# A change to a kernel

A Trainium2 kernel in Tile for eight cores. Each change is traced through the code before it is run; then its result is given, and at the end why.

## The inputs

From the reference program:

~~~python
kernel_name = 'mk_seq_postln_d1_jaxref_r8_2254fb'
~~~

The reference program's inputs, by name, type and shape, before any split over the cores:

~~~text
L0_attn_x: bfloat16 [2, 1024, 128]
L0_attn_in_w: bfloat16 [128, 512]
L0_attn_conv_w: bfloat16 [256, 1, 4]
L0_attn_conv_b: bfloat16 [256]
L0_attn_x_proj_w: bfloat16 [256, 96]
L0_attn_dt_w: bfloat16 [64, 256]
L0_attn_dt_b: bfloat16 [256]
L0_attn_A_log: bfloat16 [256, 16]
L0_attn_D: bfloat16 [256]
L0_attn_out_w: bfloat16 [256, 128]
L0_attn_norm_w: bfloat16 [128]
L0_ffn_centroids: bfloat16 [8, 128]
L0_ffn_ln_g: bfloat16 [8, 128]
L0_ffn_ln_b: bfloat16 [8, 128]
L0_ffn_w1: bfloat16 [8, 128, 512]
L0_ffn_b1: bfloat16 [8, 512]
L0_ffn_w2: bfloat16 [8, 512, 128]
L0_ffn_b2: bfloat16 [8, 128]
~~~

## The kernel

This version passes the check below.

~~~python
import math
import concourse.bass as bass
from concourse import mybir
AF = mybir.ActivationFunctionType
ALU = mybir.AluOpType
GROUP = [list(range(8))]
EPS = 1e-5
NEG = -1e30
def input_shard_spec():
    return {
        "L0_attn_x": ("core_a", None, None),
        "L0_attn_dt_w": (None, "core_b"),
        "L0_attn_dt_b": ("core_b",),
        "L0_attn_A_log": ("core_b", "hbm"),
        "L0_attn_D": ("core_b",),
    }
def kernel(tc, ins, outs):
    nc = tc.nc
    ctx = []
    def enter(cm):
        v = cm.__enter__()
        ctx.append(cm)
        return v
    try:
        body(tc, nc, ins, outs, enter)
    finally:
        for cm in reversed(ctx):
            cm.__exit__(None, None, None)
def body(tc, nc, ins, outs, enter):
    bf, fh, f32 = mybir.dt.bfloat16, mybir.dt.float16, mybir.dt.float32
    I = lambda n: ins["L0_attn_" + n]
    F = lambda n: ins["L0_ffn_" + n]
    out = outs[0]
    V, G, S, T = nc.vector, nc.gpsimd, nc.scalar, nc.tensor
    cst = enter(tc.sbuf_pool(name="cst", bufs=1))
    wk = enter(tc.sbuf_pool(name="wk", bufs=2))
    pA = enter(tc.psum_pool(name="pA", bufs=4))
    pB = enter(tc.psum_pool(name="pB", bufs=2))
    pY = enter(tc.psum_pool(name="pY", bufs=1))
    pO = enter(tc.psum_pool(name="pO", bufs=1))
    dr = enter(tc.tile_pool(name="dr", bufs=1, space=bass.MemoryType.DRAM))
    def C(name, shape, dt=f32):
        return cst.tile(shape, dt, name=name)
    def PA(shape=(128, 512), dt=f32):
        return pA.tile(list(shape), dt, name="a", tag="a")
    xq = C("xq", [128, 8, 128], bf)
    yr = [C(f"yr{c}", [128, 8, 64], bf) for c in range(2)]
    ev = [C(f"ev{c}", [128, 8, 128], bf) for c in range(2)]
    cc = enter(tc.collective(replica_groups=GROUP, shared_outs=[xq[:], yr[0][:], yr[1][:], ev[0][:], ev[1][:]], sems=5))
    enter(tc.manual_schedule())
    def a2a(dst, src, sem):
        i = cc.remote_dma_broadcast_einops(dst[:], src, remote_sem=cc.sems[sem], rearrange="R p S f -> S p R f")
        cc.wait_inc(cc.sems[sem], i, acquire=[dst[:]])
    xr = [C(f"xr{c}", [128, 4, 128], bf) for c in range(2)]
    xsrc = I("x")[0].rearrange("(c p a) d -> c p a d", c=2, a=4)
    win = C("win", [128, 512], bf)
    cvb = C("cvb", [128, 256, 4], bf)
    nw = C("nw", [128, 1], bf)
    cb = C("cb", [128, 2], bf)
    xpw = C("xpw", [128, 2, 96], bf)
    dtw = C("dtw", [64, 128], bf)
    dtb = C("dtb", [1, 128], bf)
    alog = C("alog", [128, 8], bf)
    xs = C("xs", [128, 8, 128], bf)
    outw = C("outw", [128, 2, 128], bf)
    w1 = C("w1", [128, 8, 512], bf)
    w2 = C("w2", [128, 8, 4, 128], bf)
    glc = C("glc", [24, 128], bf)
    b1x = C("b1x", [33, 512], bf)
    b2 = C("b2", [8, 128], bf)
    Dv = C("Dv", [128, 1], bf)
    ld = nc.sync.dma_start
    ld(out=xr[0][:], in_=xsrc[0])
    ld(out=win[:], in_=I("in_w")[:, :])
    ld(out=cvb[:].rearrange("p d k -> p (d k)"), in_=I("conv_w")[:, :, :].rearrange("d o k -> o (d k)").to_broadcast([128, 1024]))
    S.dma_start(out=nw[:], in_=I("norm_w")[:].unsqueeze(1))
    ld(out=xpw[:], in_=I("x_proj_w")[:, :].rearrange("(k p) j -> p k j", k=2))
    ld(out=dtw[:], in_=I("dt_w")[:, :])
    ld(out=xr[1][:], in_=xsrc[1])
    ld(out=cb[:], in_=I("conv_b")[:].rearrange("(k p) -> p k", k=2))
    ld(out=dtb[:], in_=I("dt_b")[:].unsqueeze(0))
    ld(out=alog[:], in_=I("A_log")[:, :])
    ld(out=glc[16:24, :], in_=F("centroids")[:, :])
    ld(out=w1[:], in_=F("w1")[:, :, :].rearrange("e d f -> d e f"))
    ld(out=outw[:], in_=I("out_w")[:, :].rearrange("(h p) d -> p h d", h=2))
    ld(out=Dv[:], in_=I("D")[:].unsqueeze(1))
    ld(out=xs[:].rearrange("p s d -> p (s d)"), in_=I("x")[0].rearrange("(p s) d -> p (s d)", s=8))
    ld(out=b2[:], in_=F("b2")[:, :])
    ld(out=w2[:].rearrange("p e k d -> p e (k d)"), in_=F("w2")[:, :, :].rearrange("e (p k) d -> p e (k d)", k=4))
    S.preload_act_table_set("silu_and_others")
    zz = C("zz", [128, 512], bf)
    V.memset(zz[:], 0.0)
    id32 = C("id32", [128, 128], f32)
    G.memset(id32[:], 0.0)
    G.affine_select(out=id32[:], in_=id32[:], compare_op=ALU.not_equal, fill=1.0, base=0,
                    pattern=[[-1, 128]], channel_multiplier=1)
    ones = C("ones", [1, 512], fh)
    pw = C("pw", [128, 4], f32)
    hT = C("hT", [128, 1027], fh)
    kc = C("kc", [128, 4], f32)
    V.memset(pw[:], -0.5)
    V.memset(hT[:, 0:3], 0.0)
    V.memset(kc[:, 0:1], EPS * EPS)
    V.memset(kc[:, 1:2], EPS)
    V.memset(kc[:, 2:3], math.log(2.0))
    V.memset(kc[:, 3:4], 1.0)
    idb = C("idb", [128, 128], bf)
    idh = C("idh", [128, 128], fh)
    rhx = C("rhx", [128, 144], bf)
    V.tensor_copy(idh[:], id32[:])
    V.tensor_copy(idb[:], id32[:])
    def fill(n, pool=None):
        w = PA()
        for i in range(n):
            T.matmul(w[:], lhsT=zz[:, 0:128], rhs=zz[:], start=True, stop=True)
    V.memset(b1x[:], 0.0)
    fill(4)
    dve_pid = V.partition_id()
    dhV, nhV = (dve_pid // 2) % 2, dve_pid % 2
    sp_pid = nc.sync.partition_id()
    nhS = sp_pid % 2
    wc = C("wc", [128, 4, 256], fh)
    cb32 = C("cb32", [128, 2])
    nw32 = C("nw32", [128, 1])
    wres = C("wres", [128, 128], fh)
    Dd = C("Dd", [128, 128], fh)
    An = C("An", [128, 8])
    u = C("u", [128, 2, 1024], fh)
    uf = u[:].rearrange("p k t -> p (k t)")
    sres = C("sres", [128, 2, 512], f32)
    BT = C("BT", [128, 8, 8], fh)
    duT = C("duT", [128, 8, 128], fh)
    dlt = C("dlt", [128, 1024], f32)
    st = [C(f"st{n}", [128, 1024], bf) for n in range(8)]
    Cbc = [C(f"Cbc{c}", [128, 8, 512], fh) for c in range(2)]
    fr = [dict() for _ in range(2)]
    def stats(c):
        ssq = wk.tile([128, 4], f32, name="ssq")
        junk = wk.tile([128, 2, 128], f32, name="junk")
        junk2 = wk.tile([128, 2, 128], f32, name="junk2")
        for a in range(2):
            S.activation(junk[:, a, :], xr[c][:, a, :], AF.Square, accum_out=ssq[:, a:a + 1])
        for a in range(2, 4):
            V.scalar_tensor_tensor(out=junk2[:, a - 2, :], in0=xr[c][:, a, :], scalar=1.0, in1=xr[c][:, a, :],
                                   op0=ALU.mult, op1=ALU.mult, accum_out=ssq[:, a:a + 1])
        fr[c]["ssq"] = ssq
    def rfac(c):
        ssq = fr[c]["ssq"]
        ms = wk.tile([128, 4], f32, name="ms")
        G.tensor_scalar(out=ms[:], in0=ssq[:], scalar1=1.0 / 128, scalar2=EPS, op0=ALU.mult, op1=ALU.add)
        rr = wk.tile([128, 4], fh, name="rr")
        G.tensor_tensor(out=rr[:], in0=ms[:], in1=pw[:], op=ALU.pow)
        fr[c]["rr"] = rr
    def trans(c):
        tp = PA((128, 4, 128), bf)
        for a in range(4):
            T.transpose(tp[:, a, :], xr[c][:, a, :], idb[:])
        xt = wk.tile([128, 4, 128], fh, name="xt")
        S.copy(xt[:], tp[:])
        fr[c]["xt"] = xt
    def rbc(c):
        rb = PA((128, 4, 128))
        for a in range(4):
            T.matmul(rb[:, a, :], lhsT=fr[c]["rr"][:, a:a + 1].to_broadcast([128, 128]), rhs=idh[:], start=True, stop=True)
        V.tensor_tensor(out=hT[:, 3 + c * 512:3 + (c + 1) * 512].rearrange("d (p a) -> d a p", a=4),
                        in0=fr[c]["xt"][:], in1=rb[:], op=ALU.mult)
    def conv_mm(c, m, ks):
        if ks[0] == 0:
            fr[c]["up", m] = PA()
        up = fr[c]["up", m]
        for k in ks:
            T.matmul(up[:], lhsT=wc[:, k, m * 128:(m + 1) * 128], rhs=hT[:, c * 512 + k:c * 512 + k + 512],
                     start=(k == 0), stop=(k == 3))
    def conv_act(c, m):
        S.activation(u[:, m, c * 512:(c + 1) * 512], fr[c]["up", m][:], AF.Silu, bias=cb32[:, m:m + 1])
    def conv(c, m):
        conv_mm(c, m, range(4))
        conv_act(c, m)
    def res_mm(c):
        rp = PA()
        T.matmul(rp[:], lhsT=wres[:], rhs=hT[:, 3 + c * 512:3 + (c + 1) * 512], start=True, stop=True)
        fr[c]["rp"] = rp
    def res_act(c):
        S.activation(sres[:, c, :], fr[c]["rp"][:], AF.Silu)
    pj = [dict() for _ in range(2)]
    wdt = C("wdt", [128, 2, 128], fh)
    def prep_dt():
        xpt = PA((64, 2, 128), bf)
        for k in range(2):
            T.transpose(xpt[:, k, :], xpw[:, k, 0:64], idb[:])
        xT = C("xpT", [64, 2, 128], bf)
        S.copy(xT[:], xpt[:])
        fr[0]["xpT"] = xT
    def prep_wdt():
        xT = fr[0]["xpT"]
        wp = PA((128, 2, 128))
        for k in range(2):
            T.matmul(wp[:, k, :], lhsT=xT[:, k, :], rhs=dtw[:], start=True, stop=True)
        V.tensor_copy(wdt[:], wp[:])
    def proj_b(c):
        pb = PA((128, 4, 16))
        for t in range(4):
            for k in range(2):
                T.matmul(pb[:, t, :], lhsT=u[:, k, c * 512 + t * 128:c * 512 + (t + 1) * 128], rhs=xpw[:, k, 64:80],
                         start=(k == 0), stop=(k == 1))
        V.tensor_copy(BT[:, 4 * c:4 * c + 4, :], pb[:, :, bass.ds(nhV * 8, 8)])
    def proj_c(c, eng):
        sl = slice(c * 512, (c + 1) * 512)
        pc = PA((16, 512))
        for k in range(2):
            T.matmul(pc[:], lhsT=xpw[:, k, 80:96], rhs=u[:, k, sl], start=(k == 0), stop=(k == 1))
        cs = wk.tile([16, 512], fh, name="cs")
        if eng is V:
            V.tensor_copy(cs[:], pc[:])
        else:
            S.copy(cs[:], pc[:])
        scr = dr.tile([16, 512], fh, name=f"scr{c}")
        nc.sync.dma_start(out=scr[:], in_=cs[:])
        for hf in range(2):
            nc.sync.dma_start(out=Cbc[c][:, 4 * hf:4 * hf + 4, :],
                              in_=scr[bass.ds(nhS * 8 + 4 * hf, 4), :].unsqueeze(0).to_broadcast([128, 4, 512]))
    def proj_x(c, eng):
        px = PA()
        T.matmul(px[:], lhsT=dtb[:], rhs=ones[:], start=True, stop=False)
        for k in range(2):
            T.matmul(px[:], lhsT=wdt[:, k, :], rhs=u[:, k, c * 512:(c + 1) * 512], start=False, stop=(k == 1))
        ab = wk.tile([128, 512], f32, name="ab")
        if eng is V:
            V.tensor_scalar(out=ab[:].bitcast(mybir.dt.uint32), in0=px[:].bitcast(mybir.dt.uint32), scalar1=0x7FFFFFFF, scalar2=None, op0=ALU.bitwise_and)
        else:
            S.activation(ab[:], px[:], AF.Abs)
        pj[c]["px"], pj[c]["ab"] = px, ab
    def splus(c):
        px, ab = pj[c]["px"], pj[c]["ab"]
        ex = wk.tile([128, 512], f32, name="ex")
        S.activation(ex[:], ab[:], AF.Exp, scale=-1.0)
        ln = wk.tile([128, 512], f32, name="ln")
        S.activation(ln[:], ex[:], AF.Ln, bias=1.0)
        pj[c]["px"], pj[c]["ln"] = px, ln
    def delta(c):
        sl = slice(c * 512, (c + 1) * 512)
        V.scalar_tensor_tensor(out=dlt[:, sl], in0=pj[c]["px"][:], scalar=0.0, in1=pj[c]["ln"][:], op0=ALU.max, op1=ALU.add)
        du = wk.tile([128, 512], fh, name="du")
        V.tensor_tensor(out=du[:], in0=dlt[:, sl], in1=uo[:, sl], op=ALU.mult)
        pj[c]["du"] = du
    def dutr(c):
        du = pj[c]["du"]
        pt = PA((128, 4, 128), fh)
        for t in range(4):
            T.transpose(pt[:, t, :], du[:, t * 128:(t + 1) * 128], idh[:])
        V.tensor_copy(duT[:, 4 * c:4 * c + 4, :], pt[:])
    uo = C("uo", [128, 1024], fh)
    def uown(c):
        V.tensor_copy(uo[:, c * 512:(c + 1) * 512], uf[:, bass.ds(dhV * 1024 + c * 512, 512)])
    dgs = {}
    def diag(c, n):
        d = wk.tile([128, 4, 128], fh, name="dg", bufs=8)
        G.affine_select(out=d[:], in_=BT[:, 4 * c:4 * c + 4, n].unsqueeze(2).to_broadcast([128, 4, 128]),
                        compare_op=ALU.is_equal, fill=0.0, base=0, pattern=[[0, 4], [-1, 128]], channel_multiplier=1)
        dgs[c, n] = d
    dAs, bds = {}, {}
    def expA(c, n):
        d = wk.tile([128, 512], f32, name="dA", bufs=9)
        S.activation(d[:], dlt[:, c * 512:(c + 1) * 512], AF.Exp, scale=An[:, n:n + 1])
        dAs[c, n] = d
    def bdm(c, n):
        bd = pB.tile([128, 512], f32, name="bd")
        for t in range(4):
            T.matmul(bd[:, t * 128:(t + 1) * 128], lhsT=duT[:, 4 * c + t, :], rhs=dgs[c, n][:, t, :], start=True, stop=True)
        bds[c, n] = bd
    def scan(c, n):
        V.tensor_tensor_scan(out=st[n][:, c * 512:(c + 1) * 512], data0=dAs[c, n][:], data1=bds[c, n][:],
                             initial=(0.0 if c == 0 else st[n][:, 511:512]), op0=ALU.mult, op1=ALU.add)
    ys = [None, None]
    def cmul(c, n, eng):
        sc = wk.tile([128, 512], bf, name="sc", bufs=6)
        eng.tensor_tensor(out=sc[:], in0=st[n][:, c * 512:(c + 1) * 512], in1=Cbc[c][:, n, :], op=ALU.mult)
        scs[c, n] = sc
    def ymm(c, n):
        if n == 0:
            ys[c] = pY.tile([128, 512], f32, name="y")
        T.matmul(ys[c][:], lhsT=idb[:], rhs=scs.pop((c, n))[:], start=(n == 0), stop=(n == 7))
    scs = {}
    def ymd(c):
        T.matmul(ys[c][:], lhsT=Dd[:], rhs=uo[:, c * 512:(c + 1) * 512], start=False, stop=False)
    def gate(c):
        yg = wk.tile([128, 8, 64], bf, name="yg")
        V.tensor_tensor(out=yg[:], in0=ys[c][:].rearrange("d (j s) -> d s j", s=8),
                        in1=sres[:, c, :].rearrange("d (j s) -> d s j", s=8), op=ALU.mult)
        a2a(yr[c], yg[:], 1 + c)
    MB = C("MB", [128, 2, 512], bf)
    glT = C("glT", [128, 24])
    iot = C("iot", [128, 8], mybir.dt.uint32)
    LM = C("LM", [128, 8, 128], bf)
    CE = C("CE", [33, 8, 32], bf)
    ohs = [C(f"oh{c}", [128, 4, 32], bf) for c in range(2)]
    owx = C("owx", [128, 2, 144], bf)
    xqT = C("xqT", [128, 2, 128], bf)
    avg = C("avg", [128, 128], f32)
    def consts_late():
        G.iota(iot[:], pattern=[[1, 8]], base=0, channel_multiplier=0)
        G.memset(CE[0:32], 1.0)
        G.affine_select(out=CE[0:32], in_=CE[0:32], compare_op=ALU.is_equal, fill=0.0, base=0,
                        pattern=[[-1, 8], [1, 32]], channel_multiplier=0)
        G.affine_select(out=CE[0:32], in_=CE[0:32], compare_op=ALU.is_equal, fill=0.0, base=0,
                        pattern=[[0, 8], [-1, 32]], channel_multiplier=1)
        G.memset(CE[32:33], NEG)
        G.affine_select(out=CE[32:33], in_=CE[32:33], compare_op=ALU.not_equal, fill=0.0, base=0,
                        pattern=[[-1, 8], [1, 32]], channel_multiplier=0)
        for o in ohs:
            G.memset(o[:], 0.0)
        G.memset(avg[:], 1.0 / 128)
    def loads_pool():
        G.dma_start(out=glc[0:8, :], in_=F("ln_g")[:, :])
        G.dma_start(out=glc[8:16, :], in_=F("ln_b")[:, :])
        G.dma_start(out=b1x[0:8, :], in_=F("b1")[:, :])
    def prep_gl():
        gp = PA((128, 24), bf)
        T.transpose(gp[:], glc[:], idb[0:24, 0:24])
        V.tensor_copy(glT[:], gp[:])
    def lmask():
        lf = LM[:].rearrange("p e c -> p (e c)")
        for g in range(2):
            V.tensor_copy(lf[:, 516 * g:516 * g + 484:161], glT[:, 8 + 4 * g:12 + 4 * g])
    def mb_mm(g, js):
        if js[0] < 0:
            pj[0]["mb", g] = PA()
        mp = pj[0]["mb", g]
        for j in js:
            if j < 0:
                T.matmul(mp[:], lhsT=CE[:, 4 * g:4 * g + 4, :], rhs=b1x[:], start=True, stop=False)
            else:
                T.matmul(mp[:], lhsT=LM[:, 4 * g + j, :], rhs=w1[:, 4 * g + j, :], start=False, stop=(j == 3))
    def mb_act(g, eng):
        (V.tensor_copy if eng is V else S.copy)(MB[:, g, :], pj[0]["mb", g][:])
    pa = {}
    def prep_aff1():
        mp = PA((128, 8))
        T.matmul(mp[:], lhsT=avg[:], rhs=glT[:, 16:24], start=True, stop=True)
        ot = PA((128, 2, 128), bf)
        for h in range(2):
            T.transpose(ot[:, h, :], outw[:, h, :], idb[:])
        pa["mp"], pa["ot"] = mp, ot
    def prep_affv():
        c2 = C("c2", [128, 8])
        V.tensor_tensor(out=c2[:], in0=glT[:, 16:24], in1=pa["mp"][:], op=ALU.subtract)
        pa["c2"] = c2
    def prep_affo():
        oT = C("oT", [128, 2, 128])
        S.copy(oT[:], pa["ot"][:])
        pa["oT"] = oT
        G.tensor_scalar(out=rhx[:, 0:128], in0=id32[:], scalar1=2.0, scalar2=1.0, op0=ALU.mult, op1=ALU.mult)
        G.tensor_copy(owx[:, :, 0:128], outw[:])
    def prep_aff2():
        oc = PA((128, 2, 8))
        for h in range(2):
            T.matmul(oc[:, h, :], lhsT=pa["oT"][:, h, :], rhs=pa["c2"][:], start=True, stop=True)
        pa["oc"] = oc
    def prep_aff3():
        c2, oc = pa["c2"], pa["oc"]
        V.tensor_copy(owx[:, :, 128:136], oc[:])
        V.tensor_scalar(out=rhx[:, 128:136], in0=c2[:], scalar1=2.0, scalar2=None, op0=ALU.mult)
        V.scalar_tensor_tensor(out=rhx[:, 136:144], in0=c2[:], scalar=2.0, in1=rhx[:, 128:136], op0=ALU.mult, op1=ALU.subtract)
        V.tensor_tensor(out=owx[:, :, 136:144], in0=oc[:], in1=owx[:, :, 128:136], op=ALU.subtract)
    def prep_x():
        xp = PA((128, 2, 128), bf)
        for b in range(2):
            T.transpose(xp[:, b, :], xq[:, 4 * b, :], idb[:])
        pa["xp"] = xp
    def prep_xa():
        S.copy(xqT[:], pa["xp"][:])
    def tail(c):
        po = pO.tile([128, 144], f32, name="po")
        for q in range(5):
            for b in range(2):
                ob = po[64 * b:64 * b + 64, :]
                if q == 0:
                    T.matmul(ob, lhsT=xqT[:, b, 64 * c:64 * c + 64], rhs=rhx[:], start=True, stop=False)
                else:
                    T.matmul(ob, lhsT=yr[c][:, 4 * b + q - 1, :], rhs=owx[:, (q - 1) // 2, :], start=False, stop=(q == 4))
        yield 0
        bs = wk.tile([128, 6], f32, name="bs")
        V.bn_stats(out=bs[:], in_=po[:, 0:128])
        mv = wk.tile([128, 2], f32, name="mv")
        V.bn_aggr(out=mv[:], in_=bs[:])
        rs = wk.tile([128, 4], f32, name="rs")
        S.activation(rs[:, 0:1], mv[:, 1:2], AF.Ln, scale=1.0 + EPS, bias=kc[:, 0:1])
        S.activation(rs[:, 1:2], rs[:, 0:1], AF.Exp, scale=-0.5)
        S.activation(rs[:, 2:3], mv[:, 1:2], AF.Ln, bias=kc[:, 1:2])
        S.activation(rs[:, 3:4], rs[:, 2:3], AF.Exp, scale=-0.5, bias=kc[:, 2:3])
        af = wk.tile([128, 8], f32, name="af")
        V.tensor_copy(af[:], po[:, 128:136])
        V.tensor_tensor(out=af[:], in0=af[:], in1=po[:, 136:144], op=ALU.add)
        mx = wk.tile([128, 8], f32, name="mx")
        V.max(out=mx[:], in_=af[:])
        yield 1
        xn = wk.tile([128, 128], bf, name="xn")
        V.tensor_scalar(out=xn[:], in0=po[:, 0:128], scalar1=mv[:, 0:1], scalar2=rs[:, 1:2], op0=ALU.subtract, op1=ALU.mult)
        ix = wk.tile([128, 8], mybir.dt.uint32, name="ix")
        V.max_index(out=ix[:], in_max=mx[:], in_values=af[:])
        oh = ohs[c]
        V.tensor_tensor(out=oh[:, :, 0:8], in0=iot[:].unsqueeze(1).to_broadcast([128, 4, 8]),
                        in1=ix[:, 0:1].unsqueeze(1).to_broadcast([128, 4, 8]), op=ALU.is_equal)
        tp = PA((128, 128), bf)
        T.transpose(tp[:], xn[:], idb[:])
        xnT = wk.tile([128, 128], bf, name="xnT")
        yield 2
        S.copy(xnT[:], tp[:])
        hs = {}
        def zexp(es, zs, dve):
            for e, zp in zip(es, zs):
                for k in range(4):
                    T.matmul(zp[:, k, :], lhsT=w1[:, e, k::4], rhs=xe[:, e, :], start=(k == 0), stop=False)
            for k in range(4):
                for e, zp in zip(es, zs):
                    j = e % 4
                    T.matmul(zp[:, k, :], lhsT=MB[32 * j:32 * j + 32, e // 4, k::4], rhs=ohT[32 * j:32 * j + 32, :],
                             start=False, stop=(k == 3))
            for e, zp in zip(es, zs):
                h = wk.tile([128, 4, 128], bf, name="h", bufs=9)
                if e in dve:
                    V.tensor_scalar(out=h[:], in0=zp[:], scalar1=0.0, scalar2=None, op0=ALU.max)
                else:
                    S.activation(h[:], zp[:], AF.Relu)
                hs[e] = h
        def second(e):
            for k in range(4):
                T.matmul(fp, lhsT=hs[e][:, k, :], rhs=w2[:, e, k, :], start=False, stop=(e == 7 and k == 3))
        xe = wk.tile([128, 8, 128], bf, name="xe")
        for e in range(8):
            if c == 0:
                G.tensor_scalar(out=xe[:, e, :], in0=xnT[:], scalar1=glT[:, e:e + 1], scalar2=1.0, op0=ALU.mult, op1=ALU.mult)
            else:
                V.tensor_scalar(out=xe[:, e, :], in0=xnT[:], scalar1=glT[:, e:e + 1], scalar2=None, op0=ALU.mult)
        to = PA((128, 128), bf)
        T.transpose(to[:], oh[:].rearrange("p a b -> p (a b)"), idb[:])
        ohT = wk.tile([128, 128], bf, name="ohT")
        S.copy(ohT[:], to[:])
        if c == 0:
            zexp(range(0, 4), [PA((128, 4, 128)) for _ in range(4)], ())
            yield 25
        al = wk.tile([128, 4], f32, name="al")
        V.tensor_scalar(out=al[:, 0:1], in0=mx[:, 0:1], scalar1=rs[:, 3:4], scalar2=-160.0, op0=ALU.mult, op1=ALU.max)
        S.activation(al[:, 1:2], al[:, 0:1], AF.Exp, scale=-0.5)
        x2 = wk.tile([128, 128], f32, name="x2")
        V.tensor_scalar(out=x2[:], in0=po[:, 0:128], scalar1=mv[:, 0:1], scalar2=rs[:, 3:4], op0=ALU.subtract, op1=ALU.mult)
        yield 3
        if c == 1:
            zexp(range(0, 4), [PA((128, 4, 128)) for _ in range(4)], (1, 3))
        yield 4
        alp = wk.tile([128, 2], f32, name="alp")
        V.tensor_scalar(out=alp[:, 0:1], in0=al[:, 1:2], scalar1=1.0, scalar2=None, op0=ALU.add)
        V.reciprocal(alp[:, 1:2], alp[:, 0:1])
        fp = pY.tile([128, 512], f32, name="y")[:, 0:128]
        zexp(range(4, 8), [pB.tile([128, 4, 128], f32, name="bd") for _ in range(2)] + [PA((128, 4, 128)) for _ in range(2)], (5, 7))
        yield 5
        T.matmul(fp, lhsT=ohT[0:8, :], rhs=b2[:], start=True, stop=False)
        for e in range(8):
            second(e)
        yield 6
        o = wk.tile([128, 128], f32, name="o")
        V.scalar_tensor_tensor(out=o[:], in0=fp, scalar=alp[:, 1:2], in1=x2[:], op0=ALU.mult, op1=ALU.add)
        bs2 = wk.tile([128, 6], f32, name="bs2")
        V.bn_stats(out=bs2[:], in_=o[:])
        mv2 = wk.tile([128, 2], f32, name="mv2")
        V.bn_aggr(out=mv2[:], in_=bs2[:])
        r2 = wk.tile([128, 2], f32, name="r2")
        S.activation(r2[:, 0:1], mv2[:, 1:2], AF.Ln, bias=kc[:, 1:2])
        S.activation(r2[:, 1:2], r2[:, 0:1], AF.Exp, scale=-0.5)
        on = wk.tile([128, 128], bf, name="on")
        V.tensor_scalar(out=on[:], in0=o[:], scalar1=mv2[:, 0:1], scalar2=r2[:, 1:2], op0=ALU.subtract, op1=ALU.mult)
        i = cc.remote_dma_broadcast_einops(ev[c][:], on[:], remote_sem=cc.sems[3 + c], repeat="R p f -> S p R f")
        cc.wait_inc(cc.sems[3 + c], i, acquire=[ev[c][:]])
        dst = out[:, c * 512:(c + 1) * 512, :].rearrange("b (j s) d -> b j (s d)", s=8)
        nc.sync.dma_start(out=dst, in_=ev[c][:].rearrange("p r d -> p (r d)"))
        yield 7
    stats(0)
    loads_pool()
    trans(0)
    fill(4)
    rfac(0)
    V.memset(ones[:], 1.0)
    V.memset(b1x[32:33, :], 1.0)
    V.tensor_copy(nw32[:], nw[:])
    wcm = lambda m: V.scalar_tensor_tensor(
        out=wc[:, :, 128 * m:128 * m + 128], in0=cvb[:, 128 * m:128 * m + 128, :].rearrange("p d k -> p k d"), scalar=nw32[:, 0:1],
        in1=win[:, 128 * m:128 * m + 128].unsqueeze(1).to_broadcast([128, 4, 128]), op0=ALU.mult, op1=ALU.mult)
    wcm(0)
    prep_dt()
    rbc(0)
    trans(1)
    V.tensor_copy(cb32[:], cb[:])
    wcm(1)
    fill(1)
    stats(1)
    consts_late()
    rfac(1)
    V.memset(LM[:], 0.0)
    conv(0, 0)
    conv(0, 1)
    prep_wdt()
    prep_gl()
    lmask()
    S.preload_act_table_set("natural_log_exp_and_others")
    proj_x(0, V)
    S.activation(An[:], alog[:], AF.Exp)
    splus(0)
    proj_b(0)
    proj_c(0, V)
    rbc(1)
    V.tensor_scalar(out=An[:], in0=An[:], scalar1=-1.0, scalar2=None, op0=ALU.mult)
    uown(0)
    for n in range(8):
        diag(0, n)
    mb_mm(0, (-1, 0, 1, 2, 3))
    prep_aff1()
    fill(2)
    delta(0)
    expA(0, 0)
    prep_affv()
    V.tensor_scalar(out=wres[:], in0=win[:, bass.ds(dhV * 128 + 256, 128)], scalar1=nw32[:, 0:1], scalar2=None, op0=ALU.mult)
    dutr(0)
    conv_mm(1, 0, (0, 1))
    for n in range(1, 8):
        expA(0, n)
    bdm(0, 0)
    bdm(0, 1)
    mb_act(0, V)
    S.preload_act_table_set("silu_and_others")
    POOLN = (0, 2, 3, 5, 6)
    a2a(xq, xs[:], 0)
    conv_mm(1, 0, (2, 3))
    conv_act(1, 0)
    scan(0, 0)
    bdm(0, 2)
    conv_mm(1, 1, (0, 1))
    scan(0, 1)
    bdm(0, 3)
    conv_mm(1, 1, (2, 3))
    conv_act(1, 1)
    V.tensor_scalar(out=Dd[:], in0=id32[:], scalar1=Dv[:, 0:1], scalar2=0.5, op0=ALU.mult, op1=ALU.mult)
    scan(0, 2)
    bdm(0, 4)
    res_mm(0)
    res_act(0)
    fill(1)
    scan(0, 3)
    bdm(0, 5)
    cmul(0, 0, G)
    cmul(0, 2, G)
    cmul(0, 1, V)
    ymm(0, 0)
    proj_x(1, S)
    res_mm(1)
    res_act(1)
    S.preload_act_table_set("natural_log_exp_and_others")
    splus(1)
    proj_b(1)
    proj_c(1, S)
    cmul(0, 3, G)
    scan(0, 4)
    bdm(0, 6)
    ymm(0, 1)
    ymd(0)
    diag(1, 0)
    uown(1)
    scan(0, 5)
    bdm(0, 7)
    diag(1, 1)
    ymm(0, 2)
    ymm(0, 3)
    fill(1)
    cmul(0, 4, V)
    cmul(0, 5, G)
    scan(0, 6)
    prep_x()
    ymm(0, 4)
    diag(1, 2)
    cmul(0, 6, G)
    for n in range(3, 8):
        diag(1, n)
    fill(3)
    delta(1)
    expA(1, 0)
    dutr(1)
    expA(1, 1)
    prep_xa()
    for n in range(2, 8):
        expA(1, n)
    scan(0, 7)
    bdm(1, 0)
    bdm(1, 1)
    cmul(0, 7, V)
    ymm(0, 5)
    ymm(0, 6)
    ymm(0, 7)
    t0 = tail(0)
    prep_affo()
    scan(1, 0)
    gate(0)
    bdm(1, 2)
    prep_aff2()
    fill(1)
    mb_mm(1, (-1, 0))
    scan(1, 1)
    bdm(1, 3)
    mb_mm(1, (1, 2, 3))
    mb_act(1, S)
    cmul(1, 0, G)
    cmul(1, 1, V)
    prep_aff3()
    scan(1, 2)
    bdm(1, 4)
    ymm(1, 0)
    ymm(1, 1)
    ymd(1)
    cmul(1, 2, G)
    next(t0)
    scan(1, 3)
    bdm(1, 5)
    fill(1)
    next(t0)
    cmul(1, 3, G)
    scan(1, 4)
    bdm(1, 6)
    next(t0)
    ymm(1, 2)
    fill(2)
    scan(1, 5)
    bdm(1, 7)
    fill(1)
    next(t0)
    cmul(1, 4, V)
    cmul(1, 5, G)
    ymm(1, 3)
    scan(1, 6)
    cmul(1, 6, V)
    ymm(1, 4)
    ymm(1, 6)
    scan(1, 7)
    cmul(1, 7, V)
    ymm(1, 5)
    ymm(1, 7)
    gate(1)
    next(t0)
    next(t0)
    next(t0)
    next(t0)
    t1 = tail(1)
    next(t1)
    fill(4)
    next(t1)
    next(t1)
    next(t1)
    next(t0)
    for _ in t1:
        pass
~~~

## The check

Each version is built for the chip and then run in the instruction-level simulator with its race detector on. The run must end, and the outputs must be finite and agree with the reference within bounds. A version can fail by a data race, a semaphore race, a deadlock, NaN or inf, wrong values, a read of memory that it has not written, or a refusal by the build. The simulator fills memory that was never written with NaN and refuses most reads of bytes that still belong to an earlier tile. Tile gives a tile its slot at its first write; tiles of one tag take their slots in the order in which the code first writes them, while other ready work may be reordered; a deadlock over slots is found when the kernel is built. The race detector takes semaphore waits and drains, with what follows from them, as order. Queue order serves between TensorE's matmuls and transposes, except in the row-tile case below; on another engine it does not order a compute instruction's write after an earlier compute instruction's read, whatever the distance. It also counts as data races, when nothing orders them, two engines on one PSUM bank and 32-partition quadrant, reads included; two matmuls from different row tiles of one tiling mode into one bank and quadrant; and two Pool instructions in which different Q7 cores both read or both write the same 16 partitions, the cores being counted from each operand's start partition. A wait on an engine's compute instruction covers its earlier compute instructions. Most reads of SBUF or PSUM bytes last written under another tensor's name are refused, padding included.

## Change 1, to the kernel above

~~~diff
--- before.py
+++ after.py
@@ -86,7 +86,6 @@
     ld(out=Dv[:], in_=I("D")[:].unsqueeze(1))
     ld(out=xs[:].rearrange("p s d -> p (s d)"), in_=I("x")[0].rearrange("(p s) d -> p (s d)", s=8))
     ld(out=b2[:], in_=F("b2")[:, :])
-    ld(out=w2[:].rearrange("p e k d -> p e (k d)"), in_=F("w2")[:, :, :].rearrange("e (p k) d -> p e (k d)", k=4))
     S.preload_act_table_set("silu_and_others")
     zz = C("zz", [128, 512], bf)
     V.memset(zz[:], 0.0)
@@ -109,10 +108,10 @@
     rhx = C("rhx", [128, 144], bf)
     V.tensor_copy(idh[:], id32[:])
     V.tensor_copy(idb[:], id32[:])
-    def fill(n, pool=None):
-        w = PA()
+    pob = pO.tile([128, 512], f32, name="po")
+    def fill(n):
         for i in range(n):
-            T.matmul(w[:], lhsT=zz[:, 0:128], rhs=zz[:], start=True, stop=True)
+            T.matmul(pob[:, 144:512], lhsT=zz[:, 0:128], rhs=zz[:, 0:368], start=True, stop=True)
     V.memset(b1x[:], 0.0)
     fill(4)
     dve_pid = V.partition_id()
@@ -197,23 +196,25 @@
         for k in range(2):
             T.matmul(wp[:, k, :], lhsT=xT[:, k, :], rhs=dtw[:], start=True, stop=True)
         V.tensor_copy(wdt[:], wp[:])
+    def load_w2():
+        ld(out=w2[:].rearrange("p e k d -> p e (k d)"), in_=F("w2")[:, :, :].rearrange("e (p k) d -> p e (k d)", k=4))
     def proj_b(c):
         pb = PA((128, 4, 16))
         for t in range(4):
             for k in range(2):
                 T.matmul(pb[:, t, :], lhsT=u[:, k, c * 512 + t * 128:c * 512 + (t + 1) * 128], rhs=xpw[:, k, 64:80],
                          start=(k == 0), stop=(k == 1))
-        V.tensor_copy(BT[:, 4 * c:4 * c + 4, :], pb[:, :, bass.ds(nhV * 8, 8)])
-    def proj_c(c, eng):
-        sl = slice(c * 512, (c + 1) * 512)
+        pj[c]["pb"] = pb
+    def bcopy(c):
+        V.tensor_copy(BT[:, 4 * c:4 * c + 4, :], pj[c]["pb"][:, :, bass.ds(nhV * 8, 8)])
+    def proj_c(c):
         pc = PA((16, 512))
         for k in range(2):
-            T.matmul(pc[:], lhsT=xpw[:, k, 80:96], rhs=u[:, k, sl], start=(k == 0), stop=(k == 1))
+            T.matmul(pc[:], lhsT=xpw[:, k, 80:96], rhs=u[:, k, c * 512:(c + 1) * 512], start=(k == 0), stop=(k == 1))
+        pj[c]["pc"] = pc
+    def ccopy(c, eng):
         cs = wk.tile([16, 512], fh, name="cs")
-        if eng is V:
-            V.tensor_copy(cs[:], pc[:])
-        else:
-            S.copy(cs[:], pc[:])
+        (V.tensor_copy if eng is V else S.copy)(cs[:], pj[c]["pc"][:])
         scr = dr.tile([16, 512], fh, name=f"scr{c}")
         nc.sync.dma_start(out=scr[:], in_=cs[:])
         for hf in range(2):
@@ -248,7 +249,9 @@
         pt = PA((128, 4, 128), fh)
         for t in range(4):
             T.transpose(pt[:, t, :], du[:, t * 128:(t + 1) * 128], idh[:])
-        V.tensor_copy(duT[:, 4 * c:4 * c + 4, :], pt[:])
+        pj[c]["pt"] = pt
+    def ducopy(c):
+        V.tensor_copy(duT[:, 4 * c:4 * c + 4, :], pj[c]["pt"][:])
     uo = C("uo", [128, 1024], fh)
     def uown(c):
         V.tensor_copy(uo[:, c * 512:(c + 1) * 512], uf[:, bass.ds(dhV * 1024 + c * 512, 512)])
@@ -349,19 +352,26 @@
         oT = C("oT", [128, 2, 128])
         S.copy(oT[:], pa["ot"][:])
         pa["oT"] = oT
-        G.tensor_scalar(out=rhx[:, 0:128], in0=id32[:], scalar1=2.0, scalar2=1.0, op0=ALU.mult, op1=ALU.mult)
-        G.tensor_copy(owx[:, :, 0:128], outw[:])
     def prep_aff2():
         oc = PA((128, 2, 8))
         for h in range(2):
             T.matmul(oc[:, h, :], lhsT=pa["oT"][:, h, :], rhs=pa["c2"][:], start=True, stop=True)
-        pa["oc"] = oc
+        ocs = C("ocs", [128, 2, 8])
+        S.copy(ocs[:], oc[:])
+        pa["oc"] = ocs
     def prep_aff3():
         c2, oc = pa["c2"], pa["oc"]
-        V.tensor_copy(owx[:, :, 128:136], oc[:])
-        V.tensor_scalar(out=rhx[:, 128:136], in0=c2[:], scalar1=2.0, scalar2=None, op0=ALU.mult)
-        V.scalar_tensor_tensor(out=rhx[:, 136:144], in0=c2[:], scalar=2.0, in1=rhx[:, 128:136], op0=ALU.mult, op1=ALU.subtract)
-        V.tensor_tensor(out=owx[:, :, 136:144], in0=oc[:], in1=owx[:, :, 128:136], op=ALU.subtract)
+        G.tensor_scalar(out=rhx[:, 0:128], in0=id32[:], scalar1=2.0, scalar2=1.0, op0=ALU.mult, op1=ALU.mult)
+        G.tensor_copy(owx[:, :, 0:128], outw[:])
+        c22 = C("c22", [128, 8])
+        G.tensor_copy(owx[:, :, 128:136], oc[:])
+        G.tensor_scalar(out=c22[:], in0=c2[:], scalar1=2.0, scalar2=1.0, op0=ALU.mult, op1=ALU.mult)
+        G.tensor_copy(rhx[:, 128:136], c22[:])
+        G.tensor_tensor(out=rhx[:, 136:144], in0=c22[:], in1=rhx[:, 128:136], op=ALU.subtract)
+        G.tensor_tensor(out=owx[:, :, 136:144], in0=oc[:], in1=owx[:, :, 128:136], op=ALU.subtract)
+    w1g = C("w1g", [128, 8, 512], bf)
+    def prep_w1g(e):
+        S.mul(w1g[:, e, :], w1[:, e, :], glT[:, e:e + 1])
     def prep_x():
         xp = PA((128, 2, 128), bf)
         for b in range(2):
@@ -370,7 +380,7 @@
     def prep_xa():
         S.copy(xqT[:], pa["xp"][:])
     def tail(c):
-        po = pO.tile([128, 144], f32, name="po")
+        po = pob[:, 0:144]
         for q in range(5):
             for b in range(2):
                 ob = po[64 * b:64 * b + 64, :]
@@ -386,84 +396,80 @@
         rs = wk.tile([128, 4], f32, name="rs")
         S.activation(rs[:, 0:1], mv[:, 1:2], AF.Ln, scale=1.0 + EPS, bias=kc[:, 0:1])
         S.activation(rs[:, 1:2], rs[:, 0:1], AF.Exp, scale=-0.5)
-        S.activation(rs[:, 2:3], mv[:, 1:2], AF.Ln, bias=kc[:, 1:2])
-        S.activation(rs[:, 3:4], rs[:, 2:3], AF.Exp, scale=-0.5, bias=kc[:, 2:3])
         af = wk.tile([128, 8], f32, name="af")
         V.tensor_copy(af[:], po[:, 128:136])
         V.tensor_tensor(out=af[:], in0=af[:], in1=po[:, 136:144], op=ALU.add)
         mx = wk.tile([128, 8], f32, name="mx")
         V.max(out=mx[:], in_=af[:])
         yield 1
+        ix = wk.tile([128, 8], mybir.dt.uint32, name="ix")
+        V.max_index(out=ix[:], in_max=mx[:], in_values=af[:])
         xn = wk.tile([128, 128], bf, name="xn")
         V.tensor_scalar(out=xn[:], in0=po[:, 0:128], scalar1=mv[:, 0:1], scalar2=rs[:, 1:2], op0=ALU.subtract, op1=ALU.mult)
-        ix = wk.tile([128, 8], mybir.dt.uint32, name="ix")
-        V.max_index(out=ix[:], in_max=mx[:], in_values=af[:])
         oh = ohs[c]
         V.tensor_tensor(out=oh[:, :, 0:8], in0=iot[:].unsqueeze(1).to_broadcast([128, 4, 8]),
                         in1=ix[:, 0:1].unsqueeze(1).to_broadcast([128, 4, 8]), op=ALU.is_equal)
+        yield 2
         tp = PA((128, 128), bf)
         T.transpose(tp[:], xn[:], idb[:])
         xnT = wk.tile([128, 128], bf, name="xnT")
-        yield 2
         S.copy(xnT[:], tp[:])
+        to = PA((128, 128), bf)
+        T.transpose(to[:], oh[:].rearrange("p a b -> p (a b)"), idb[:])
+        ohT = wk.tile([128, 128], bf, name="ohT")
+        if c == 0:
+            S.copy(ohT[:], to[:])
+        else:
+            V.tensor_copy(ohT[:], to[:])
+        S.activation(rs[:, 2:3], mv[:, 1:2], AF.Ln, bias=kc[:, 1:2])
+        S.activation(rs[:, 3:4], rs[:, 2:3], AF.Exp, scale=-0.5, bias=kc[:, 2:3])
+        yield 3
         hs = {}
         def zexp(es, zs, dve):
-            for e, zp in zip(es, zs):
-                for k in range(4):
-                    T.matmul(zp[:, k, :], lhsT=w1[:, e, k::4], rhs=xe[:, e, :], start=(k == 0), stop=False)
             for k in range(4):
                 for e, zp in zip(es, zs):
                     j = e % 4
                     T.matmul(zp[:, k, :], lhsT=MB[32 * j:32 * j + 32, e // 4, k::4], rhs=ohT[32 * j:32 * j + 32, :],
-                             start=False, stop=(k == 3))
+                             start=(k == 0), stop=False)
             for e, zp in zip(es, zs):
+                for k in range(4):
+                    T.matmul(zp[:, k, :], lhsT=w1g[:, e, k::4], rhs=xnT[:], start=False, stop=(k == 3))
                 h = wk.tile([128, 4, 128], bf, name="h", bufs=9)
                 if e in dve:
                     V.tensor_scalar(out=h[:], in0=zp[:], scalar1=0.0, scalar2=None, op0=ALU.max)
                 else:
                     S.activation(h[:], zp[:], AF.Relu)
                 hs[e] = h
-        def second(e):
-            for k in range(4):
-                T.matmul(fp, lhsT=hs[e][:, k, :], rhs=w2[:, e, k, :], start=False, stop=(e == 7 and k == 3))
-        xe = wk.tile([128, 8, 128], bf, name="xe")
-        for e in range(8):
-            if c == 0:
-                G.tensor_scalar(out=xe[:, e, :], in0=xnT[:], scalar1=glT[:, e:e + 1], scalar2=1.0, op0=ALU.mult, op1=ALU.mult)
-            else:
-                V.tensor_scalar(out=xe[:, e, :], in0=xnT[:], scalar1=glT[:, e:e + 1], scalar2=None, op0=ALU.mult)
-        to = PA((128, 128), bf)
-        T.transpose(to[:], oh[:].rearrange("p a b -> p (a b)"), idb[:])
-        ohT = wk.tile([128, 128], bf, name="ohT")
-        S.copy(ohT[:], to[:])
-        if c == 0:
-            zexp(range(0, 4), [PA((128, 4, 128)) for _ in range(4)], ())
-            yield 25
+        zexp(range(0, 4), [PA((128, 4, 128)) for _ in range(4)], (1, 3) if c else ())
+        yield 4
         al = wk.tile([128, 4], f32, name="al")
         V.tensor_scalar(out=al[:, 0:1], in0=mx[:, 0:1], scalar1=rs[:, 3:4], scalar2=-160.0, op0=ALU.mult, op1=ALU.max)
         S.activation(al[:, 1:2], al[:, 0:1], AF.Exp, scale=-0.5)
         x2 = wk.tile([128, 128], f32, name="x2")
         V.tensor_scalar(out=x2[:], in0=po[:, 0:128], scalar1=mv[:, 0:1], scalar2=rs[:, 3:4], op0=ALU.subtract, op1=ALU.mult)
-        yield 3
-        if c == 1:
-            zexp(range(0, 4), [PA((128, 4, 128)) for _ in range(4)], (1, 3))
-        yield 4
         alp = wk.tile([128, 2], f32, name="alp")
         V.tensor_scalar(out=alp[:, 0:1], in0=al[:, 1:2], scalar1=1.0, scalar2=None, op0=ALU.add)
         V.reciprocal(alp[:, 1:2], alp[:, 0:1])
+        yield 5
+        if c == 0:
+            z2 = [PA((128, 4, 128)) for _ in range(4)]
+        else:
+            z2 = [pB.tile([128, 4, 128], f32, name="bd") for _ in range(2)] + [PA((128, 4, 128)) for _ in range(2)]
+        zexp(range(4, 8), z2, (5, 7) if c else ())
+        yield 6
         fp = pY.tile([128, 512], f32, name="y")[:, 0:128]
-        zexp(range(4, 8), [pB.tile([128, 4, 128], f32, name="bd") for _ in range(2)] + [PA((128, 4, 128)) for _ in range(2)], (5, 7))
-        yield 5
         T.matmul(fp, lhsT=ohT[0:8, :], rhs=b2[:], start=True, stop=False)
         for e in range(8):
-            second(e)
-        yield 6
+            for k in range(4):
+                T.matmul(fp, lhsT=hs[e][:, k, :], rhs=w2[:, e, k, :], start=False, stop=(e == 7 and k == 3))
+        yield 7
         o = wk.tile([128, 128], f32, name="o")
         V.scalar_tensor_tensor(out=o[:], in0=fp, scalar=alp[:, 1:2], in1=x2[:], op0=ALU.mult, op1=ALU.add)
         bs2 = wk.tile([128, 6], f32, name="bs2")
         V.bn_stats(out=bs2[:], in_=o[:])
         mv2 = wk.tile([128, 2], f32, name="mv2")
         V.bn_aggr(out=mv2[:], in_=bs2[:])
+        yield 8
         r2 = wk.tile([128, 2], f32, name="r2")
         S.activation(r2[:, 0:1], mv2[:, 1:2], AF.Ln, bias=kc[:, 1:2])
         S.activation(r2[:, 1:2], r2[:, 0:1], AF.Exp, scale=-0.5)
@@ -473,7 +479,7 @@
         cc.wait_inc(cc.sems[3 + c], i, acquire=[ev[c][:]])
         dst = out[:, c * 512:(c + 1) * 512, :].rearrange("b (j s) d -> b j (s d)", s=8)
         nc.sync.dma_start(out=dst, in_=ev[c][:].rearrange("p r d -> p (r d)"))
-        yield 7
+        yield 9
     stats(0)
     loads_pool()
     trans(0)
@@ -500,158 +506,167 @@
     conv(0, 1)
     prep_wdt()
     prep_gl()
-    lmask()
+    uown(0)
     S.preload_act_table_set("natural_log_exp_and_others")
     proj_x(0, V)
     S.activation(An[:], alog[:], AF.Exp)
     splus(0)
     proj_b(0)
-    proj_c(0, V)
+    bcopy(0)
+    proj_c(0)
+    ccopy(0, V)
     rbc(1)
-    V.tensor_scalar(out=An[:], in0=An[:], scalar1=-1.0, scalar2=None, op0=ALU.mult)
-    uown(0)
+    G.tensor_scalar(out=An[:], in0=An[:], scalar1=-1.0, scalar2=1.0, op0=ALU.mult, op1=ALU.mult)
     for n in range(8):
         diag(0, n)
+    prep_aff1()
+    prep_affo()
+    delta(0)
+    lmask()
     mb_mm(0, (-1, 0, 1, 2, 3))
-    prep_aff1()
-    fill(2)
-    delta(0)
-    expA(0, 0)
     prep_affv()
     V.tensor_scalar(out=wres[:], in0=win[:, bass.ds(dhV * 128 + 256, 128)], scalar1=nw32[:, 0:1], scalar2=None, op0=ALU.mult)
+    conv_mm(1, 0, (0, 1))
     dutr(0)
-    conv_mm(1, 0, (0, 1))
-    for n in range(1, 8):
+    ducopy(0)
+    expA(0, 0)
+    mb_act(0, S)
+    for n in range(1, 5):
         expA(0, n)
     bdm(0, 0)
     bdm(0, 1)
-    mb_act(0, V)
     S.preload_act_table_set("silu_and_others")
     POOLN = (0, 2, 3, 5, 6)
+    load_w2()
     a2a(xq, xs[:], 0)
+    scan(0, 0)
     conv_mm(1, 0, (2, 3))
     conv_act(1, 0)
-    scan(0, 0)
+    conv_mm(1, 1, (0, 1, 2, 3))
+    conv_act(1, 1)
+    scan(0, 1)
     bdm(0, 2)
-    conv_mm(1, 1, (0, 1))
-    scan(0, 1)
-    bdm(0, 3)
-    conv_mm(1, 1, (2, 3))
-    conv_act(1, 1)
-    V.tensor_scalar(out=Dd[:], in0=id32[:], scalar1=Dv[:, 0:1], scalar2=0.5, op0=ALU.mult, op1=ALU.mult)
-    scan(0, 2)
-    bdm(0, 4)
     res_mm(0)
     res_act(0)
-    fill(1)
+    res_mm(1)
+    res_act(1)
+    scan(0, 2)
+    bdm(0, 3)
+    prep_aff2()
+    prep_aff3()
+    bdm(0, 4)
+    proj_x(1, S)
+    S.preload_act_table_set("natural_log_exp_and_others")
+    expA(0, 5)
+    splus(1)
+    proj_b(1)
+    proj_c(1)
+    ccopy(1, S)
+    expA(0, 6)
+    expA(0, 7)
     scan(0, 3)
+    V.tensor_scalar(out=Dd[:], in0=id32[:], scalar1=Dv[:, 0:1], scalar2=0.5, op0=ALU.mult, op1=ALU.mult)
     bdm(0, 5)
     cmul(0, 0, G)
     cmul(0, 2, G)
     cmul(0, 1, V)
+    scan(0, 4)
     ymm(0, 0)
-    proj_x(1, S)
-    res_mm(1)
-    res_act(1)
-    S.preload_act_table_set("natural_log_exp_and_others")
-    splus(1)
-    proj_b(1)
-    proj_c(1, S)
+    mb_mm(1, (-1, 0, 1))
+    bdm(0, 6)
+    mb_mm(1, (2, 3))
+    mb_act(1, S)
     cmul(0, 3, G)
-    scan(0, 4)
-    bdm(0, 6)
+    bcopy(1)
+    uown(1)
     ymm(0, 1)
     ymd(0)
+    ymm(0, 2)
+    cmul(0, 4, V)
     diag(1, 0)
-    uown(1)
+    diag(1, 1)
     scan(0, 5)
     bdm(0, 7)
-    diag(1, 1)
-    ymm(0, 2)
     ymm(0, 3)
-    fill(1)
-    cmul(0, 4, V)
+    prep_x()
     cmul(0, 5, G)
+    ymm(0, 4)
+    delta(1)
+    dutr(1)
+    prep_xa()
+    expA(1, 0)
     scan(0, 6)
-    prep_x()
-    ymm(0, 4)
     diag(1, 2)
     cmul(0, 6, G)
     for n in range(3, 8):
         diag(1, n)
-    fill(3)
-    delta(1)
-    expA(1, 0)
-    dutr(1)
-    expA(1, 1)
-    prep_xa()
-    for n in range(2, 8):
+    ducopy(1)
+    scan(0, 7)
+    for n in range(1, 8):
         expA(1, n)
-    scan(0, 7)
     bdm(1, 0)
+    ymm(0, 5)
     bdm(1, 1)
+    ymm(0, 6)
     cmul(0, 7, V)
-    ymm(0, 5)
-    ymm(0, 6)
     ymm(0, 7)
+    for e in range(5):
+        prep_w1g(e)
     t0 = tail(0)
-    prep_affo()
     scan(1, 0)
     gate(0)
     bdm(1, 2)
-    prep_aff2()
-    fill(1)
-    mb_mm(1, (-1, 0))
+    fill(2)
     scan(1, 1)
     bdm(1, 3)
-    mb_mm(1, (1, 2, 3))
-    mb_act(1, S)
+    fill(2)
     cmul(1, 0, G)
     cmul(1, 1, V)
-    prep_aff3()
     scan(1, 2)
+    next(t0)
     bdm(1, 4)
     ymm(1, 0)
     ymm(1, 1)
     ymd(1)
     cmul(1, 2, G)
-    next(t0)
+    cmul(1, 3, G)
     scan(1, 3)
     bdm(1, 5)
     fill(1)
-    next(t0)
-    cmul(1, 3, G)
+    ymm(1, 2)
+    next(t0)
+    for e in range(5, 8):
+        prep_w1g(e)
     scan(1, 4)
     bdm(1, 6)
-    next(t0)
-    ymm(1, 2)
-    fill(2)
+    ymm(1, 3)
+    cmul(1, 4, G)
+    next(t0)
+    next(t0)
     scan(1, 5)
+    next(t0)
     bdm(1, 7)
-    fill(1)
-    next(t0)
-    cmul(1, 4, V)
     cmul(1, 5, G)
-    ymm(1, 3)
+    ymm(1, 4)
     scan(1, 6)
-    cmul(1, 6, V)
-    ymm(1, 4)
+    cmul(1, 6, G)
+    ymm(1, 5)
+    scan(1, 7)
     ymm(1, 6)
-    scan(1, 7)
     cmul(1, 7, V)
-    ymm(1, 5)
     ymm(1, 7)
     gate(1)
-    next(t0)
     next(t0)
     next(t0)
     next(t0)
     t1 = tail(1)
     next(t1)
     fill(4)
+    next(t0)
     next(t1)
     next(t1)
+    next(t0)
     next(t1)
-    next(t0)
     for _ in t1:
         pass
+    next(t0, None)
~~~

### Trace

1. Hunks in order.
- The `w2` load leaves the early list and becomes `load_w2()`.
- `fill` stops taking `PA()` and writes `pob[:, 144:512]`, the pO bank. `po` becomes `pob[:, 0:144]`.
- `proj_b`, `proj_c` and `dutr` split off `bcopy`, `ccopy` and `ducopy`, so tag "a" tiles live longer.
- `prep_aff2` copies `oc` to `ocs`; `prep_aff3` moves to G with new `c22`.
- `w1g` [128,8,512] replaces `xe`, scaled by `S.mul`.
- The tail has new yields, MB matmuls first with `start=(k == 0)`, and four tag "a" tiles for `z2` at c=0.
- The main sequence is reordered.

2. Shared bank: can `fill` destroy `po`? Each `start=True` clears bits over the whole bank, not data. It would hurt only between the q=0 and q=4 matmuls. Those ten are issued inside one `next`, before `yield 0`, so no `fill` falls between them. For q=0, b=0 clears partitions 0-63 and b=1 clears 64-127, so the halves do not touch each other. Data left with cleared bits is read as usual; `bdm` already does this with four `start=True` matmuls per bank.

3. Can a `fill` matmul write the bank while V reads `po`? The cases are `fill(1)` after the first `next(t0)` and `fill(4)` after `next(t1)`. Columns 144:512 and 0:128 are disjoint, but the Trainium skill's PSUM page makes bank and quadrant the unit of collision. Both slices belong to the single tile `pob`, and Tile serializes a same-bank pair of two engines within a tensor. `V.bn_stats(out=bs[:], in_=po[:, 0:128])` therefore waits for the fill as well. The next PE write to the bank likewise waits for V's reads. Closed by the one tile name.

4. `po` reuse by t1. The t0 yields are: call 1→0, 2→1, 3→2, 4→3, 5→4, 6→5, 7→6, 8→7. The last read of `po` by t0 is `x2`, in call 6. `t1`'s matmuls come after call 8, so they are traced as writes after that read. `pO` gets no second tile, so no slot wait arises.

5. Tag "a", four slots: is there ever a fifth live tile?
- After `proj_x(0)`: px, with pb and pc in turn copied out, then rbc; at `prep_aff1` px, mp, ot = 3.
- `prep_affo` frees ot and `delta(0)` frees px before `mb_mm(0)`: mp and mb.
- After `prep_affv`: mb, then up, then pt from `dutr(0)` = 3; `ducopy` and `mb_act` free two, and `conv_act(1, 0)` the third.
- `conv_mm(1, 1)`, both `res_mm` and `oc` are each read before the next.
- px1, pb1, pc = 3; `ccopy(1, S)` frees pc; `mb_mm(1)` makes 3 again; `mb_act` and `bcopy(1)` free two.
- `prep_x`: px1 and xp; `delta(1)` frees px1; `dutr(1)`: xp and pt; both freed by `prep_xa` and `ducopy(1)`.
The maximum is 3.

6. `zexp` now first-writes all four z tiles at k=0, so it needs all four slots. At t0 call 5, `tp` and `to` were copied out in call 4 and nothing else is open. At call 7, the four Relu reads of call 5 release the slots. For t1, `tp` and `to` are copied before `yield 3`, and `z2` takes two "bd" slots whose scans are over. No cycle.

7. Other tags. "bd" has two slots: after `scan(0, 2)` come bdm(0,3) and bdm(0,4), two live; `scan(0, 3)` precedes bdm(0,5). The c=1 trips keep the same pairing, ending with `scan(1, 5)`, bdm(1,7), `scan(1, 6)`. "dA" has nine: eight for c=0 plus expA(1,0) before `scan(0, 6)`; the other seven come after `scan(0, 7)`. "dg" has eight: diag(1,0) follows bdm(0,6), so seven are released. "h" has nine: t0 uses eight, all read in call 8, before t1's first. "sc" never exceeds six, and every `scs.pop` key exists: ymm(1,6) follows cmul(1,6). "y": ys[1] starts after `gate(0)`; t0's `fp` starts after `gate(1)`; t1's `fp` comes after t0's call 9, which reads `fp`.

8. MB first. k=0 has `start=True`, clearing the bank over all four quadrants since M=128. k=1..3 find clear bits and overwrite. The `w1g` matmuls then find set bits and add, so each k group sums correctly. -1e30 first and the small term second still gives Relu 0. Could different row tiles meet in one bank? Expert e uses rows 32j only in its own tile, j = e % 4, so no bank sees two 32-row positions between reads. The following 128-row matmul is another tiling mode, as in `proj_x` with K=1 then 128. For slot reuse, Relu waits for PE and PE waits for Relu.

9. Values. `w1g[d,e,f] = w1[d,e,f] * glT[d,e]` equals the old scaling of xnT, with one bf16 rounding either way. `w1g[:, e, k::4]` matches the old slice. All eight experts are written: 0..4 before t0, 5..7 after call 2; calls 5 and 7 read 0..3 and 4..7. `S.mul` with a [128,1] scale maps to the scale operand that ScalarE takes per partition.

10. `prep_aff3` on G: does any operand lie in PSUM? `pa["oc"] = ocs` is SBUF, as are `c2`, `c22`, `rhx` and `owx`. `rhx[:, 136:144]` is 2c2 minus its bf16 rounding, the old residual. All operands start at partition 0, so Q7 cores match. `c2` is written by `prep_affv` and `oT` by `prep_affo`, both before `prep_aff2`; `rhx` and `owx` are complete before call 1.

11. First reads after moving. `uown(0)` follows both c=0 convs. `lmask()` follows the LM memset and `prep_gl`, and precedes `mb_mm(0)`. An is negated before `expA(0, 0)`. `rs[:, 3:4]` is written in call 4, read in call 6. `load_w2()` precedes the only `w2` read, in call 8. `Dd` precedes `ymd(0)`.

12. Collectives: sems 0, 1, 2, 3, 4 are still used once each, with `acquire` unchanged. t0 call 10 sends ev0; t1 sends ev1 later; `next(t0, None)` ends t0 cleanly. SBUF grows by about 4 KiB net (w1g 8, xe minus 4), far from full.

13. Weighing: no fault survives. The riskiest access is `fill` into the bank that V reads as `po`, held by the single tile `pob`, on which same-bank accesses of two engines are serialized. The second risk is the four-slot demand in `zexp`, met because `tp` and `to` are copied first. A pass is forecast.

Verdict before the run: it passes the check (chance of passing: 85 in 100).

### Result

The version read memory that it had not written, or went out of bounds.

~~~text
concourse.bass_interp.WorkerFailure: Worker process crashed during simulation: 1 (exit code 1), 2 (exit code 1), 3 (exit code 1), 4 (exit code 1), 5 (exit code 1), 7 (exit code 1), 8 (exit code 1)
Worker 1 raised RuntimeError: Attempt to read data for sbuf tensor st3_205 (id: 52) accessed memory that's uninitialized
(The other workers' errors are in this exception's `raised`, and on stderr.)
~~~

## Trying a fix

Worker 1 read sbuf tensor `st3_205`, that is `st[3]`, before it was written. Only `scan(c, 3)` writes it: columns 0:512 for c=0 and 512:1024 for c=1. Its readers are the two `cmul` calls and the `initial` of `scan(1, 3)`. Change 1 put `cmul(1, 3, G)` directly after `cmul(1, 2, G)` and before `scan(1, 3)`, so G reads `st[3][:, 512:1024]` while only 0:512 is written. Tile makes a read wait only for writes earlier in the code. In the kernel before the change, `scan(1, 3)` came first. The repair has to put the scan before the multiply; moving this `cmul` just behind it keeps every other order. The other fifteen `cmul` calls all follow their own scans, so the slip occurs once.

~~~diff
--- before.py
+++ after.py
@@ -630,6 +630,6 @@
     ymd(1)
     cmul(1, 2, G)
+    scan(1, 3)
     cmul(1, 3, G)
-    scan(1, 3)
     bdm(1, 5)
     fill(1)
~~~

`scan(1, 3)` now writes columns 512:1024 of `st[3]` before G reads them, and `ymm(1, 3)` still follows. The order of first writes in tag "sc" and the order on each engine's queue stay the same; no byte is added. A recount finds every `bdm` before its scan and two "bd" tiles live at most. The remaining risk is a fault that this read hid in the tail, above all around `pob`, shared by `fill` and `po`. A pass is forecast. Chance of passing: 88 in 100.

The patched version passed the check.

The pass bears out the single cause and shows that the check finds no second fault behind it; the patched version was not run on a chip. The patch cures the fault: G now multiplies states already scanned. It gives up only an order in which that product could not be right, and the rest of change 1 stays. Raising `scan(1, 3)` one line would be the same edit; `cmul(1, 3, G)` could also stand anywhere later, before `ymm(1, 3)`.

## Why change 1 failed

The rule that decides the case is program order: Tile derives dependencies from accesses as they are traced, so a scan issued later becomes a write after the read and cannot feed it. The refusal comes from the simulator, which fills unwritten memory with NaN. Before the change, the scan's place ahead of its multiply was the only protection.

A chip would be harmed too: the multiply would use stale SBUF bytes, and `ymm(1, 3)` would add them into y (not run).

The trace in hindsight. Step 7 stopped short: its statements hold, but it counted the slots of "sc", "bd" and "dA" and checked that "every `scs.pop` key exists", which proves only that each `cmul` precedes its `ymm`. It never asked whether each `scan(c, n)` precedes its `cmul(c, n, ...)`, and took the c=1 order as sound. Step 11, "First reads after moving", covered `uown`, `lmask`, An, `rs`, `w2` and `Dd`, but not `st`.

The printed diff shows it: `+    cmul(1, 3, G)` is added directly above the unchanged `scan(1, 3)`, while the old line after it is deleted.

Step 12's net growth of about 4 KiB stands: `xe` was a 2 KiB `wk` tile in a pool with bufs=2, so 4 KiB is removed against 8 KiB for `w1g`, before the small `ocs` and `c22`. Step 13's "no fault survives" is false, because steps 7 and 11 left this pair unchecked. Its two named risks, the shared bank of `pob` and the four slots in `zexp`, did not fail in the patched version. Step 5's "The maximum is 3" holds only for the sequence before the tail: in `zexp` four tiles of tag "a" are live, as step 6 counts, and there is still no fifth.

To carry over. When a change reorders a hand-written issue sequence, pair every consumer with the call that writes its exact slice, for each (c, n), whichever of the two moved, and confirm that the writer is issued first. Slot counts and dictionary keys do not show this.
